# Attention denominator without the masked-key term, with a conditional second pass over all batches for extreme scores

A Trainium2 kernel in Tile, reviewed for correctness before it was run.

## The reference

~~~python
import numpy as np
import jax
import jax.numpy as jnp
def _softmax(x, axis=-1):
    return jax.nn.softmax(x, axis=axis)
def _gelu(x):
    return jax.nn.gelu(x, approximate=True)
def _silu(x):
    return jax.nn.silu(x)
def _sigmoid(x):
    return jax.nn.sigmoid(x)
def _layernorm(x, axis=-1, eps=1e-05):
    m = jnp.mean(x, axis=axis, keepdims=True)
    v = jnp.var(x, axis=axis, keepdims=True)
    return (x - m) / jnp.sqrt(v + eps)
def _scatter_add(tgt, idx, src, axis=0):
    return tgt.at[idx].add(src)
def _segment_sum(src, seg, n):
    return jax.ops.segment_sum(src, seg, n)
kernel_name = 'mk_prb_d1_jaxref_r4_87b623'
def setup_inputs(seed: int=0):
    np.random.seed(seed)
    _w = jnp.asarray
    def _L0_attn_setup():
        import jax, jax.numpy as jnp
        import numpy as np
        D_MODEL = 256
        N_HEADS = 16
        D_K = D_MODEL // N_HEADS
        SEQ = 1024
        BATCH = 2
        LOCAL_WINDOW = 128
        SCALE = 1.0 / float(np.sqrt(D_K))
        INIT = 1.0 / float(np.sqrt(D_MODEL))
        def _local_mask(seq_len: int) -> jnp.ndarray:
            i = jnp.arange(seq_len)[:, None]
            j = jnp.arange(seq_len)[None, :]
            return (j <= i) & (j >= i - LOCAL_WINDOW)
        key = jax.random.key(seed)
        ks = jax.random.split(key, 9)
        mk = lambda k: jax.random.normal(k, (D_MODEL, D_MODEL), dtype=jnp.float32) * INIT
        return {'x': jax.random.normal(ks[0], (BATCH, SEQ, D_MODEL), dtype=jnp.float32), 'Wq': mk(ks[1]), 'bq': jnp.zeros((D_MODEL,), jnp.float32), 'Wk': mk(ks[2]), 'bk': jnp.zeros((D_MODEL,), jnp.float32), 'Wv': mk(ks[3]), 'bv': jnp.zeros((D_MODEL,), jnp.float32), 'Wo': mk(ks[4]), 'bo': jnp.zeros((D_MODEL,), jnp.float32)}
    _L0_attn_in = _L0_attn_setup()
    def _L0_ffn_setup():
        import jax, jax.numpy as jnp
        import numpy as np
        E = 8
        H = 256
        M = 512
        K = 2
        SE = 1
        BSZ, SEQ = (2, 256)
        W_SCALE = 0.02
        key = jax.random.key(seed)
        ks = jax.random.split(key, 9)
        return {'x': jax.random.normal(ks[0], (BSZ, SEQ, H), jnp.float32), 'gate_w': jax.random.normal(ks[1], (E, H), jnp.float32) * W_SCALE, 'beta': jnp.zeros((E,), jnp.float32), 'gate_proj_w': jax.random.normal(ks[2], (E, H, M), jnp.float32) * W_SCALE, 'up_proj_w': jax.random.normal(ks[3], (E, H, M), jnp.float32) * W_SCALE, 'down_proj_w': jax.random.normal(ks[4], (E, M, H), jnp.float32) * W_SCALE, 'shared_gate_w': jax.random.normal(ks[5], (SE, H, M), jnp.float32) * W_SCALE, 'shared_up_w': jax.random.normal(ks[6], (SE, H, M), jnp.float32) * W_SCALE, 'shared_down_w': jax.random.normal(ks[7], (SE, M, H), jnp.float32) * W_SCALE}
    _L0_ffn_in = _L0_ffn_setup()
    _d = {'L0_attn_x': _L0_attn_in['x'], 'L0_attn_Wq': _L0_attn_in['Wq'], 'L0_attn_bq': _L0_attn_in['bq'], 'L0_attn_Wk': _L0_attn_in['Wk'], 'L0_attn_bk': _L0_attn_in['bk'], 'L0_attn_Wv': _L0_attn_in['Wv'], 'L0_attn_bv': _L0_attn_in['bv'], 'L0_attn_Wo': _L0_attn_in['Wo'], 'L0_attn_bo': _L0_attn_in['bo'], 'L0_ffn_gate_w': _L0_ffn_in['gate_w'], 'L0_ffn_beta': _L0_ffn_in['beta'], 'L0_ffn_gate_proj_w': _L0_ffn_in['gate_proj_w'], 'L0_ffn_up_proj_w': _L0_ffn_in['up_proj_w'], 'L0_ffn_down_proj_w': _L0_ffn_in['down_proj_w'], 'L0_ffn_shared_gate_w': _L0_ffn_in['shared_gate_w'], 'L0_ffn_shared_up_w': _L0_ffn_in['shared_up_w'], 'L0_ffn_shared_down_w': _L0_ffn_in['shared_down_w']}
    _x0 = _d['L0_attn_x']
    _d['L0_attn_x'] = jax.random.normal(jax.random.fold_in(jax.random.key(seed), 1), (16, 512, 256), dtype=_x0.dtype)
    del _x0
    return _d
def reference(L0_attn_x, L0_attn_Wq, L0_attn_bq, L0_attn_Wk, L0_attn_bk, L0_attn_Wv, L0_attn_bv, L0_attn_Wo, L0_attn_bo, L0_ffn_gate_w, L0_ffn_beta, L0_ffn_gate_proj_w, L0_ffn_up_proj_w, L0_ffn_down_proj_w, L0_ffn_shared_gate_w, L0_ffn_shared_up_w, L0_ffn_shared_down_w):
    def _L0_attn_ref(x, Wq, bq, Wk, bk, Wv, bv, Wo, bo):
        import jax, jax.numpy as jnp
        import numpy as np
        D_MODEL = 256
        N_HEADS = 16
        D_K = D_MODEL // N_HEADS
        SEQ = 1024
        BATCH = 2
        LOCAL_WINDOW = 128
        SCALE = 1.0 / float(np.sqrt(D_K))
        INIT = 1.0 / float(np.sqrt(D_MODEL))
        def _local_mask(seq_len: int) -> jnp.ndarray:
            i = jnp.arange(seq_len)[:, None]
            j = jnp.arange(seq_len)[None, :]
            return (j <= i) & (j >= i - LOCAL_WINDOW)
        B, S, _ = x.shape
        q = (x @ Wq.T + bq).reshape(B, S, N_HEADS, D_K)
        k = (x @ Wk.T + bk).reshape(B, S, N_HEADS, D_K)
        v = (x @ Wv.T + bv).reshape(B, S, N_HEADS, D_K)
        scores = jnp.einsum('bqhd,bkhd->bhqk', q, k) * SCALE
        mask = _local_mask(S)[None, None]
        scores = jnp.where(mask, scores, jnp.float32(-10000.0))
        attn = jax.nn.softmax(scores, axis=-1) + jnp.float32(1e-09)
        ctx = jnp.einsum('bhqk,bkhd->bqhd', attn, v).reshape(B, S, D_MODEL)
        return ctx @ Wo.T + bo
    def _L0_ffn_ref(x, gate_w, beta, gate_proj_w, up_proj_w, down_proj_w, shared_gate_w, shared_up_w, shared_down_w):
        import jax, jax.numpy as jnp
        import numpy as np
        E = 8
        H = 256
        M = 512
        K = 2
        SE = 1
        BSZ, SEQ = (2, 256)
        W_SCALE = 0.02
        B0, S0, H0 = x.shape
        xt = x.reshape(-1, H0)
        B = xt.shape[0]
        logits = xt @ gate_w.T
        _, idx = jax.lax.top_k(logits + beta, K)
        probs = jax.nn.sigmoid(jnp.take_along_axis(logits, idx, axis=-1))
        c = jnp.zeros((B, E), xt.dtype).at[jnp.arange(B)[:, None], idx].add(probs)
        g = jnp.einsum('bh,ehm->bem', xt, gate_proj_w)
        u = jnp.einsum('bh,ehm->bem', xt, up_proj_w)
        h = jax.nn.silu(g) * u
        eo = jnp.einsum('bem,emh->beh', h, down_proj_w)
        combined = jnp.einsum('beh,be->bh', eo, c)
        sg = jnp.einsum('bh,ehm->bem', xt, shared_gate_w)
        su = jnp.einsum('bh,ehm->bem', xt, shared_up_w)
        sh = jax.nn.silu(sg) * su
        shared_out = jnp.einsum('bem,emh->beh', sh, shared_down_w).sum(axis=1)
        return (combined + shared_out).reshape(B0, S0, H0)
    x = L0_attn_x
    xn = _layernorm(x, axis=-1)
    x = x + _L0_attn_ref(xn, L0_attn_Wq, L0_attn_bq, L0_attn_Wk, L0_attn_bk, L0_attn_Wv, L0_attn_bv, L0_attn_Wo, L0_attn_bo) + _L0_ffn_ref(xn, L0_ffn_gate_w, L0_ffn_beta, L0_ffn_gate_proj_w, L0_ffn_up_proj_w, L0_ffn_down_proj_w, L0_ffn_shared_gate_w, L0_ffn_shared_up_w, L0_ffn_shared_down_w)
    return x
_drawn_inputs = setup_inputs
def setup_inputs(seed=0):
    import zlib
    import numpy as np
    out = dict(_drawn_inputs(seed))
    spreads = {'L0_attn_bq': (0.0, 0.507),
     'L0_attn_bk': (0.0, 2.0),
     'L0_attn_bv': (0.0, 0.1),
     'L0_attn_bo': (0.0, 0.1),
     'L0_ffn_beta': (0.0, 0.654)}
    factors = {'L0_ffn_gate_w': 3.443,
     'L0_ffn_gate_proj_w': 2.948,
     'L0_ffn_up_proj_w': 2.922,
     'L0_ffn_down_proj_w': 2.916,
     'L0_ffn_shared_gate_w': 2.991,
     'L0_ffn_shared_up_w': 2.944,
     'L0_ffn_shared_down_w': 2.956}
    for name, (base, spread) in spreads.items():
        noise = np.random.default_rng([zlib.crc32(name.encode()), seed]).standard_normal(out[name].shape)
        drawn = base * np.exp(spread * noise) if base else spread * noise
        out[name] = jnp.asarray(drawn.astype(out[name].dtype))
    for name, factor in factors.items():
        out[name] = (out[name] * factor).astype(out[name].dtype)
    return out
~~~

## The kernel before

This version passed the check below.

~~~python
from contextlib import ExitStack, nullcontext
import concourse.bass as bass
import concourse.tile as tile
from concourse import mybir
from concourse.bass import ts
from concourse.masks import make_identity
from concourse._compat import with_exitstack
FP = mybir.dt.float32
I32 = mybir.dt.int32
AF = mybir.ActivationFunctionType
ALU = mybir.AluOpType
AX = mybir.AxisListType
B, S, D = 16, 512, 256
NH, DK = 16, 16
DA = DK + 1
E, M = 8, 512
P = 128
NT = S // P
TT = B * NT
KC = D // P
MC = M // P
NB = 2 * TT + E - 1
SCALE = 1.0 / DK**0.5
MASKED = -10000.0
FAR = -1.0e30
EVERY = 1.0e-9
EPS = 1.0e-5
LOW = -3.0e38
@with_exitstack
def block_kernel(ctx: ExitStack, tc: tile.TileContext, a: dict, out: bass.AP):
    nc = tc.nc
    PSUM = bass.MemoryType.PSUM
    const = ctx.enter_context(tc.tile_pool(name="const", bufs=1))
    one = ctx.enter_context(tc.tile_pool(name="one", bufs=1))
    two = ctx.enter_context(tc.tile_pool(name="two", bufs=2))
    three = ctx.enter_context(tc.tile_pool(name="three", bufs=3))
    six = ctx.enter_context(tc.tile_pool(name="six", bufs=6))
    eight = ctx.enter_context(tc.tile_pool(name="eight", bufs=8))
    dram = ctx.enter_context(tc.tile_pool(name="dram", bufs=1, space=bass.MemoryType.DRAM))
    ps_a = ctx.enter_context(tc.tile_pool(name="ps_a", bufs=5, space=PSUM))
    ps_b = ctx.enter_context(tc.tile_pool(name="ps_b", bufs=3, space=PSUM))
    def bank_a():
        return ps_a.tile([P, 512], FP, tag="a", name="a")
    def bank_b():
        return ps_b.tile([P, 512], FP, tag="b", name="b")
    xn_d = dram.tile([TT * P, D], FP, tag="xn_d", name="xn_d")
    xT_d = dram.tile([B, P, KC, S], FP, tag="xT_d", name="xT_d")
    acc_d = dram.tile([TT * P, D], FP, tag="acc_d", name="acc_d")
    y_d = dram.tile([NB * P, D], FP, tag="y_d", name="y_d")
    by_tile = lambda d, b: d[b * S : (b + 1) * S].rearrange("(t p) d -> p t d", p=P)
    WIDE = 2 * KC * M + MC * D
    def wide_tile(name):
        return three.tile([P, WIDE], FP, tag="w", name=name)
    NG = 3
    def load_x(bs):
        x_in = wide_tile("x_in").rearrange("p (b t d) -> p b t d", b=NG, d=D)
        for i, b in enumerate(bs):
            nc.sync.dma_start(
                out=x_in[:, i], in_=a["x"][b].rearrange("(t p) d -> p t d", p=P)
            )
        return {b: x_in[:, i] for i, b in enumerate(bs)}
    def load(name, shape, src):
        t = const.tile(shape, FP, tag=name, name=name)
        nc.sync.dma_start(out=t, in_=src)
        return t
    x_first = load_x([0])
    gw = load("gw", [P, KC, E], a["wv"][:, NH * DA :].rearrange("(c p) n -> p c n", p=P))
    beta = load("beta", [P, E], a["beta"].partition_broadcast(P))
    ident = const.tile([P, P], FP, tag="ident", name="ident")
    make_identity(nc, ident)
    ones = const.tile([P, P], FP, tag="ones", name="ones")
    nc.gpsimd.memset(ones, 1.0)
    masked = const.tile([P, 1], FP, tag="masked", name="masked")
    nc.gpsimd.memset(masked, MASKED)
    window = const.tile([P, 2, P], FP, tag="window", name="window")
    nc.gpsimd.memset(window, 0.0)
    nc.gpsimd.affine_select(
        out=window[:, 0], in_=window[:, 0], compare_op=ALU.is_ge, fill=FAR,
        base=0, pattern=[[1, P]], channel_multiplier=-1,
    )
    nc.gpsimd.affine_select(
        out=window[:, 1], in_=window[:, 1], compare_op=ALU.is_ge, fill=FAR,
        base=0, pattern=[[-1, P]], channel_multiplier=1,
    )
    out_prev = const.tile([P, P], FP, tag="out_prev", name="out_prev")
    nc.gpsimd.memset(out_prev, 1.0)
    nc.gpsimd.affine_select(
        out=out_prev, in_=out_prev, compare_op=ALU.is_gt, fill=0.0,
        base=0, pattern=[[1, P]], channel_multiplier=-1,
    )
    out_own = const.tile([P, P], FP, tag="out_own", name="out_own")
    nc.gpsimd.memset(out_own, 1.0)
    nc.gpsimd.affine_select(
        out=out_own, in_=out_own, compare_op=ALU.is_gt, fill=0.0,
        base=0, pattern=[[-1, P]], channel_multiplier=1,
    )
    def count(name, pattern, n, by=0, base=0):
        t = const.tile([P, n], FP, tag=name, name=name)
        nc.gpsimd.iota(
            t, pattern=pattern, base=base, channel_multiplier=by,
            allow_small_or_imprecise_dtypes=True,
        )
        return t
    lane = count("lane", [[1, P]], P)
    block_no = count("block_no", [[1, NB]], NB)
    token_no = count("token_no", [[P, TT]], TT, by=1)
    last_first = count("last_first", [[-1, E]], E, base=E)
    logits = const.tile([P, TT, E], FP, tag="logits", name="logits")
    def norm(xs):
        n = len(xs) * NT
        st = two.tile([P, NG * NT, 6], FP, tag="st", name="st")
        mv = two.tile([P, NG * NT, 2], FP, tag="mv", name="mv")
        for i, x_sb in enumerate(xs.values()):
            for t in range(NT):
                nc.vector.bn_stats(st[:, i * NT + t], x_sb[:, t])
                if t % 2:
                    yield
        for i in range(n):
            nc.vector.bn_aggr(mv[:, i], st[:, i])
        yield
        small = lambda name: two.tile([P, NG * NT], FP, tag=name, name=name)[:, :n]
        var, root, rstd, yy = small("var"), small("root"), small("rstd"), small("yy")
        nc.vector.tensor_scalar_add(var, mv[:, :n, 1], EPS)
        nc.scalar.activation(root, var, AF.Sqrt)
        yield
        nc.vector.reciprocal(rstd, root)
        nc.vector.tensor_mul(yy, rstd, rstd)
        nc.vector.tensor_mul(yy, yy, var)
        nc.vector.tensor_scalar(yy, yy, -0.5, 1.5, ALU.mult, ALU.add)
        nc.vector.tensor_mul(rstd, rstd, yy)
        yield
        for i, (b, x_sb) in enumerate(xs.items()):
            xn = two.tile([P, NT, D], FP, tag="xn", name="xn")
            for t in range(NT):
                j = i * NT + t
                nc.vector.tensor_scalar(
                    xn[:, t], x_sb[:, t], mv[:, j, 0:1], rstd[:, j : j + 1],
                    ALU.subtract, ALU.mult,
                )
                if t % 2:
                    yield
            nc.sync.dma_start(out=by_tile(xn_d, b), in_=xn)
            xT = two.tile([P, KC, S], FP, tag="xT_new", name="xT_new")
            for c in range(KC):
                tp = bank_a()
                for t in range(NT):
                    nc.tensor.transpose(tp[:, ts(t, P)], xn[:, t, ts(c, P)], ident)
                nc.scalar.copy(xT[:, c], tp)
            nc.sync.dma_start(out=xT_d[b], in_=xT)
            normed.add(b)
            yield
            pl = bank_b()
            for t in range(NT):
                for c in range(KC):
                    nc.tensor.matmul(
                        pl[:, ts(t, E)], lhsT=xT[:, c, ts(t, P)], rhs=gw[:, c],
                        start=c == 0, stop=c == KC - 1,
                    )
            nc.vector.tensor_copy(
                logits[:, ts(b, NT)], pl[:, : NT * E].rearrange("p (t e) -> p t e", t=NT)
            )
    normed = set()
    for _ in norm(x_first):
        pass
    def norms():
        groups = [range(b, min(b + NG, B)) for b in range(1, B, NG)]
        ahead = load_x(groups[0])
        for i in range(len(groups)):
            xs = ahead
            if i + 1 < len(groups):
                ahead = load_x(groups[i + 1])
            yield from norm(xs)
    wq = load("wq", [P, KC, D], a["wq"].rearrange("(c p) n -> p c n", p=P))
    wk = const.tile([P, KC, 2, P], FP, tag="wk", name="wk")
    for kc in range(KC):
        for j in range(4):
            c, s = j // 2, j % 2
            pick = lambda t: t.rearrange("p (r s d) -> p r s d", s=2, d=DK)[:, :, s]
            nc.sync.dma_start(out=pick(wk[:, kc, c]), in_=pick(a["wk"][ts(kc, P), j]))
    wv = load("wv", [P, KC, NH * DA], a["wv"][:, : NH * DA].rearrange("(c p) n -> p c n", p=P))
    bq = load("bq", [P, 2], a["bq"])
    bk_by = load("bk_by", [P, 4], a["bk"])
    bk = const.tile([P, 2], FP, tag="bk", name="bk")
    nc.vector.tensor_tensor(bk, bk_by[:, 0::2], bk_by[:, 1::2], ALU.add)
    bv = load("bv", [P, NH * DA], a["bv"].partition_broadcast(P))
    bo = load("bo", [P, D], a["bo"].partition_broadcast(P))
    wo = load("wo", [P, KC, D], a["wo"].rearrange("(c p) n -> p c n", p=P))
    def parts(t):
        n = KC * M
        return (
            t[:, :n].rearrange("p (c m) -> p c m", c=KC),
            t[:, n : 2 * n].rearrange("p (c m) -> p c m", c=KC),
            t[:, 2 * n :].rearrange("p (c n) -> p c n", c=MC),
        )
    shared_w = const.tile([P, WIDE], FP, tag="shared_w", name="shared_w")
    wg, wu, wd = parts(shared_w)
    def load_shared():
        for t, name in ((wg, "sg"), (wu, "su"), (wd, "sd")):
            nc.sync.dma_start(out=t, in_=a[name][0].rearrange("(c p) m -> p c m", p=P))
    slots = const.tile([P, TT, 2], I32, tag="slots", name="slots")
    prob = const.tile([P, 2, TT], FP, tag="prob", name="prob")
    expert = const.tile([P, NB], I32, tag="expert", name="expert")
    source = const.tile([P, NB], I32, tag="source", name="source")
    def wide(t):
        return t.unsqueeze(2).to_broadcast([P, TT, E])
    def every(t):
        return t.unsqueeze(1).to_broadcast([P, TT, E])
    def route():
        n = TT * E
        wide_a, wide_b = wide_tile("r_a"), wide_tile("r_b")
        pairs = wide_a[:, : 4 * n].rearrange("p (a k t e) -> p a k t e", a=2, k=2, e=E)
        flat, per = wide_a[:, 4 * n : 5 * n], wide_a[:, 5 * n :]
        upto, place = wide_b[:, :n], wide_b[:, n : 2 * n]
        small = wide_b[:, 2 * n : 3 * n].rearrange("p (a k t) -> p a k t", a=4, k=2)
        done = wide_b[:, 3 * n : 3 * n + NB * (E - 1)].rearrange("p (b e) -> p b e", e=E - 1)
        area, hots = pairs[:, 0], pairs[:, 1]
        score, work = area[:, 0], area[:, 1]
        nc.vector.tensor_tensor(score, logits, every(beta), ALU.add)
        pick = []
        chosen = small[:, 0]
        best = one.tile([P, TT], FP, tag="r_best", name="r_best")
        for k in range(2):
            nc.vector.tensor_reduce(best, score, AX.X, ALU.max)
            nc.vector.tensor_tensor(work, score, wide(best), ALU.is_equal)
            yield
            nc.vector.tensor_tensor(work, work, every(last_first), ALU.mult)
            nc.vector.tensor_reduce(best, work, AX.X, ALU.max)
            hot = hots[:, k]
            nc.vector.tensor_tensor(hot, every(last_first), wide(best), ALU.is_equal)
            yield
            nc.vector.tensor_tensor(work, hot, logits, ALU.mult)
            nc.vector.tensor_reduce(chosen[:, k], work, AX.X, ALU.add)
            if k == 0:
                nc.vector.scalar_tensor_tensor(score, hot, LOW, score, ALU.mult, ALU.add)
            pick.append(hot)
            yield
        nc.scalar.activation(prob, chosen, AF.Exp, scale=-1.0)
        nc.vector.tensor_scalar_add(prob, prob, 1.0)
        nc.vector.reciprocal(prob, prob)
        both = flat.rearrange("p (t e) -> p t e", e=E)
        nc.vector.tensor_tensor(both, pick[0], pick[1], ALU.add)
        before, total = bank_a(), bank_a()
        nc.tensor.matmul(before, lhsT=out_prev, rhs=flat, start=True, stop=True)
        nc.tensor.matmul(total, lhsT=ones, rhs=flat, start=True, stop=True)
        yield
        nc.vector.tensor_copy(
            per.rearrange("p (e t) -> p t e", e=E), total.rearrange("p (t e) -> p t e", e=E)
        )
        nc.vector.tensor_tensor_scan(
            upto, ones[:, 0:1].to_broadcast([P, E * TT]), per, 0.0, ALU.mult, ALU.add
        )
        by_expert = upto.rearrange("p (e t) -> p e t", e=E)
        ends = one.tile([P, 2, E], FP, tag="r_ends", name="r_ends")
        nc.vector.tensor_copy(ends[:, 0], by_expert[:, :, TT - 1])
        each = one.tile([P, E], FP, tag="r_each", name="r_each")
        nc.vector.tensor_copy(each, ends[:, 0])
        nc.vector.tensor_tensor(each[:, 1:], ends[:, 0, 1:], ends[:, 0, : E - 1], ALU.subtract)
        whole = one.tile([P, E], I32, tag="r_whole", name="r_whole")
        nc.vector.tensor_scalar_add(each, each, float(P - 1))
        nc.vector.tensor_copy(whole, each)
        nc.vector.tensor_scalar(
            whole, whole, 7, 7, ALU.logical_shift_right, ALU.logical_shift_left
        )
        nc.vector.tensor_copy(each, whole)
        nc.vector.tensor_tensor_scan(
            ends[:, 1], ones[:, 0:1].to_broadcast([P, E]), each, 0.0, ALU.mult, ALU.add
        )
        yield
        nc.vector.tensor_tensor(upto, upto, per, ALU.subtract)
        base = by_expert
        nc.vector.tensor_tensor(each[:, 1:], ends[:, 1, : E - 1], ends[:, 0, : E - 1], ALU.subtract)
        nc.vector.tensor_tensor(
            base[:, 1:], base[:, 1:],
            each[:, 1:].unsqueeze(2).to_broadcast([P, E - 1, TT]), ALU.add,
        )
        place = place.rearrange("p (t e) -> p t e", e=E)
        nc.vector.tensor_tensor(
            place, before.rearrange("p (t e) -> p t e", e=E),
            base.rearrange("p e t -> p t e"), ALU.add,
        )
        slot = small[:, 1]
        for k in range(2):
            yield
            nc.vector.tensor_tensor(work, pick[k], place, ALU.mult)
            nc.vector.tensor_reduce(slot[:, k], work, AX.X, ALU.add)
        yield
        nc.vector.tensor_copy(slots, slot.rearrange("p k t -> p t k"))
        part = one.tile([P, 2, TT, 2], I32, tag="r_part", name="r_part")
        nc.vector.tensor_single_scalar(part[:, 0], slots, 7, op=ALU.logical_shift_right)
        nc.vector.tensor_single_scalar(part[:, 1], slots, P - 1, op=ALU.bitwise_and)
        where = small[:, 2:].rearrange("p a k t -> p a (k t)").rearrange(
            "p a (t k) -> p a t k", k=2
        )
        nc.vector.tensor_copy(where, part)
        first = one.tile([P, NB], FP, tag="r_first", name="r_first")
        nc.vector.tensor_scalar_mul(first, block_no, float(P))
        nc.vector.tensor_tensor(
            done, ends[:, 1, : E - 1].unsqueeze(1).to_broadcast([P, NB, E - 1]),
            first.unsqueeze(2).to_broadcast([P, NB, E - 1]), ALU.is_le,
        )
        yield
        nc.vector.tensor_reduce(first, done, AX.X, ALU.add)
        nc.vector.tensor_copy(expert, first)
        yield
        found = bank_b()
        ready = []
        def add_ready():
            for t, k, hot_l, hot_b in ready:
                nc.tensor.matmul(
                    found[:, :NB], lhsT=hot_l, rhs=hot_b,
                    start=t == 0 and k == 0, stop=t == TT - 1 and k == 1,
                )
            ready.clear()
        for t in range(TT):
            pairs_of = []
            for k in range(2):
                hot_l = six.tile([P, P], FP, tag="hot_l", name="hot_l")
                nc.vector.tensor_scalar(
                    hot_l, lane, where[:, 1, t, k : k + 1], None, ALU.is_equal
                )
                hot_b = six.tile([P, NB], FP, tag="hot_b", name="hot_b")
                nc.vector.tensor_scalar(
                    hot_b, block_no, where[:, 0, t, k : k + 1], token_no[:, t : t + 1],
                    ALU.is_equal, ALU.mult,
                )
                pairs_of.append((t, k, hot_l, hot_b))
            add_ready()
            ready.extend(pairs_of)
            if t % 2:
                yield
        add_ready()
        nc.vector.tensor_copy(source, found[:, :NB])
    def spread(qT, t):
        for h in range(NH // 2):
            rows = slice(DK * h, DK * (h + 1))
            nc.sync.dma_start(
                out=spreads[t % 2].rearrange("p (c h) q -> p c h q", c=2)[rows, :, h],
                in_=qT[rows, :, ts(t, P)],
            )
    def project(b, into):
        xT = xT_of.pop(b)
        qT = two.tile([P, 2, S], FP, tag="qT", name="qT")
        kT = two.tile([P, 2, S], FP, tag="kT", name="kT")
        for i in range(4):
            pp = bank_a()
            for c in range(KC):
                w = wq[:, c, ts(i, P)] if i < 2 else wk[:, c, i - 2]
                nc.tensor.matmul(pp, lhsT=w, rhs=xT[:, c], start=c == 0, stop=c == KC - 1)
            if i < 2:
                nc.vector.tensor_scalar_add(qT[:, i], pp, bq[:, i : i + 1])
                if i == 1:
                    spread(qT, 0)
                    spread(qT, 1)
            else:
                nc.scalar.activation(
                    kT[:, i - 2], pp, AF.Identity, bias=bk[:, i - 2 : i - 1]
                )
            yield
        v = one.tile([P, NT, NH * DA], FP, tag="v", name="v")
        for t in range(NT):
            pv = bank_b()
            n = NH * DA
            for c in range(KC):
                nc.tensor.matmul(
                    pv[:, :n], lhsT=xT[:, c, ts(t, P)], rhs=wv[:, c],
                    start=c == 0, stop=c == KC - 1,
                )
            nc.vector.tensor_tensor(v[:, t], pv[:, :n], bv, ALU.add)
        yield
        vsum = one.tile([P, NH * DA], FP, tag="vsum", name="vsum")
        nc.gpsimd.tensor_tensor(vsum, v[:, 0], v[:, 1], ALU.add)
        for t in range(2, NT):
            nc.gpsimd.tensor_tensor(vsum, vsum, v[:, t], ALU.add)
        into.update(xT=xT, qT=qT, kT=kT, v=v, vsum=vsum)
        yield
    def attention(w):
        qT, kT, v = w["qT"], w["kT"], w["v"]
        vall = one.tile([P, NH, DA], FP, tag="vall", name="vall")
        def sum_values():
            pall = bank_b()
            nc.tensor.matmul(pall[:, : NH * DA], lhsT=ones, rhs=w["vsum"], start=True, stop=True)
            nc.scalar.mul(vall.rearrange("p h d -> p (h d)"), pall[:, : NH * DA], EVERY)
        ctxT = one.tile([P, KC, S], FP, tag="ctxT", name="ctxT")
        av, nmax, probs, probsT = {}, {}, {}, {}
        def scores(t, i):
            n0 = 0 if t else 1
            nk = (2 - n0) * P
            keys = slice((t - 1 + n0) * P, (t + 1) * P)
            if i == 0:
                nmax[t] = two.tile([P, NH], FP, tag="nmax", name="nmax")
            ps = bank_a().rearrange("p (s k) -> p s k", s=2)[:, :, :nk]
            for s in range(2):
                nc.tensor.matmul(
                    ps[:, s], lhsT=spreads[t % 2][:, 2 * i + s], rhs=kT[:, i // 4, keys],
                    start=True, stop=True,
                )
            if i == NH // 2 - 1 and t + 2 < NT:
                spread(qT, t + 2)
            pr = three.tile([P, 2, 2 * P], FP, tag="probs", name="probs")
            mask = window[:, n0:].rearrange("p a k -> p (a k)")
            for s in range(2):
                h = 2 * i + s
                nc.vector.tensor_tensor_reduce(
                    out=pr[:, s, :nk], in0=ps[:, s], in1=mask, scale=-SCALE,
                    scalar=-MASKED, op0=ALU.add, op1=ALU.min,
                    accum_out=nmax[t][:, h : h + 1],
                )
                nc.scalar.activation(
                    pr[:, s, :nk], pr[:, s, :nk], AF.Exp,
                    bias=nmax[t][:, h : h + 1], scale=-1.0,
                )
            probs[t, i] = pr
        def turn(t, i):
            nb = 2 if t else 1
            pr = probs.pop((t, i))
            tp = bank_a()
            for s in range(2):
                for k in range(nb):
                    nc.tensor.transpose(
                        tp[:, ts(s * nb + k, P)], pr[:, s, ts(k, P)], ident
                    )
            pT = three.tile([P, 4, P], FP, tag="probsT", name="probsT")
            to, n = pT.rearrange("p a q -> p (a q)"), 2 * nb * P
            if i % 2:
                nc.vector.tensor_copy(to[:, :n], tp[:, :n])
            else:
                nc.scalar.copy(to[:, :n], tp[:, :n])
            probsT[t, i] = pT
        def values(t, i):
            nb = 2 if t else 1
            if i == 0:
                av[t] = bank_b()
            pT = probsT.pop((t, i))
            for s in range(2):
                h = 2 * i + s
                for k in range(nb):
                    nc.tensor.matmul(
                        av[t][:, ts(h, DA)], lhsT=pT[:, s * nb + k],
                        rhs=v[:, t - nb + 1 + k, ts(h, DA)],
                        start=k == 0, stop=k == nb - 1,
                    )
        def finish(t):
            po = bank_b()
            for k in range(NT):
                w = out_own if k == t else out_prev if k == t - 1 else ones
                nc.tensor.matmul(
                    po[:, : NH * DA], lhsT=w, rhs=v[:, k], start=k == 0, stop=k == NT - 1
                )
            far = two.tile([P, NH], FP, tag="far", name="far")
            nc.scalar.activation(far, nmax[t], AF.Exp, bias=masked)
            tot = two.tile([P, NH, DA], FP, tag="tc", name="tot")
            nc.vector.tensor_tensor(
                tot, po[:, : NH * DA].rearrange("p (h d) -> p h d", h=NH),
                far.unsqueeze(2).to_broadcast([P, NH, DA]), ALU.mult,
            )
            nc.vector.tensor_tensor(
                tot, av.pop(t)[:, : NH * DA].rearrange("p (h d) -> p h d", h=NH), tot, ALU.add
            )
            rden = two.tile([P, NH], FP, tag="rden", name="rden")
            nc.vector.reciprocal(rden, tot[:, :, DK])
            cx = two.tile([P, NH, DK], FP, tag="cx", name="cx")
            nc.vector.tensor_tensor(
                cx, tot[:, :, :DK], rden.unsqueeze(2).to_broadcast([P, NH, DK]), ALU.mult
            )
            nc.vector.tensor_tensor(cx, cx, vall[:, :, :DK], ALU.add)
            return cx
        def turn_ctx(t, cx):
            tp = bank_b()
            flat = cx.rearrange("p h d -> p (h d)")
            for c in range(KC):
                nc.tensor.transpose(tp[:, ts(c, P)], flat[:, ts(c, P)], ident)
            nc.vector.tensor_copy(
                ctxT[:, :, ts(t, P)], tp[:, : KC * P].rearrange("p (c q) -> p c q", c=KC)
            )
        units = [(t, i) for t in range(NT) for i in range(NH // 2)]
        later = {}
        for u in range(len(units) + 7):
            if u < len(units):
                scores(*units[u])
            if 0 <= u - 2 < len(units):
                turn(*units[u - 2])
            if 0 <= u - 3 < len(units):
                t, i = units[u - 3]
                values(t, i)
                if i == NH // 2 - 1:
                    later[u + 3] = (t, finish(t))
            if u == 5:
                sum_values()
            if u in later:
                turn_ctx(*later.pop(u))
            yield
        assert not later
        w["ctxT"] = ctxT
    def gated(h, pg, pu):
        nc.scalar.activation(h, pg, AF.Tanh, scale=0.5)
        nc.vector.scalar_tensor_tensor(h, h, 1.0, pg, ALU.add, ALU.mult)
        nc.vector.scalar_tensor_tensor(h, h, 0.5, pu, ALU.mult, ALU.mult)
    def gate_up(xT):
        whole = two.tile([P, MC, S], FP, tag="h", name="h")
        h = [whole[:, m] for m in range(MC)]
        for m in range(MC):
            pg, pu = bank_a(), bank_a()
            for wt, ps in ((wg, pg), (wu, pu)):
                for c in range(KC):
                    nc.tensor.matmul(
                        ps, lhsT=wt[:, c, ts(m, P)], rhs=xT[:, c],
                        start=c == 0, stop=c == KC - 1,
                    )
                    if c < KC - 1 or wt is wg:
                        yield
            gated(h[m], pg, pu)
            yield
        return h
    def add_product(acc, t, parts):
        po = bank_b()
        for n, (l, r) in enumerate(parts):
            nc.tensor.matmul(
                po[:, :D], lhsT=l, rhs=r, start=n == 0, stop=n == len(parts) - 1
            )
            if n == MC // 2 - 1:
                yield
        nc.vector.tensor_tensor(acc[:, t], po[:, :D], acc[:, t], ALU.add)
    def load_turned(b):
        xT = two.tile([P, KC, S], FP, tag="xT", name="xT")
        nc.sync.dma_start(out=xT, in_=xT_d[b])
        return xT
    summed = set()
    def load_sums(b):
        acc = three.tile([P, NT, D], FP, tag="acc", name="acc")
        if b in summed:
            nc.sync.dma_start(out=acc, in_=by_tile(acc_d, b))
            return acc
        nc.sync.dma_start(out=acc, in_=by_tile(a["x"].rearrange("b s d -> (b s) d"), b))
        nc.gpsimd.tensor_tensor(
            acc, acc, bo.unsqueeze(1).to_broadcast([P, NT, D]), ALU.add
        )
        summed.add(b)
        return acc
    def early(b):
        assert b not in summed or b in put_out
        xT, acc = load_turned(b), load_sums(b)
        h = yield from gate_up(xT)
        for t in range(NT):
            yield from add_product(acc, t, [(h[m][:, ts(t, P)], wd[:, m]) for m in range(MC)])
            yield
        nc.sync.dma_start(out=by_tile(acc_d, b), in_=acc)
        shared_done.add(b)
    shared_done = set()
    def output(b, w):
        assert b not in summed or b in shared_done
        ctxT = w["ctxT"]
        acc = load_sums(b)
        last = fill_done and b in shared_done
        if last:
            adding = add_routed(b, acc)
            next(adding)
        for t in range(NT):
            for _ in add_product(acc, t, [(ctxT[:, c, ts(t, P)], wo[:, c]) for c in range(KC)]):
                pass
        if last:
            for _ in adding:
                pass
            nc.sync.dma_start(out=by_tile(out.rearrange("b s d -> (b s) d"), b), in_=acc)
            finished.add(b)
        else:
            nc.sync.dma_start(out=by_tile(acc_d, b), in_=acc)
            put_out.add(b)
    put_out, finished = set(), set()
    def experts():
        gathered, turned, weights, hidden, made, sums = {}, {}, {}, {}, {}, {}
        issued = [None]
        def fetch_weights(i):
            t = wide_tile("w")
            with tc.issue_after(issued[0].ins) if issued[0] else nullcontext():
                e = nc.sync.value_load(expert[0:1, i : i + 1], min_val=0, max_val=E - 1)
                for t_part, name in zip(parts(t), ("gp", "up", "dp")):
                    issued[0] = nc.sync.dma_start(
                        out=t_part,
                        in_=a[name][bass.ds(e, 1)].rearrange("o (c p) m -> p (o c) m", p=P),
                    )
            weights[i] = parts(t)
        def gather(i):
            g = three.tile([P, D], FP, tag="xg", name="xg")
            nc.gpsimd.indirect_dma_start(
                out=g, out_offset=None, in_=xn_d,
                in_offset=bass.IndirectOffsetOnAxis(ap=source[:, i : i + 1], axis=0),
            )
            gathered[i] = g
        def turn(i):
            g = gathered.pop(i)
            tp = bank_b()
            for c in range(KC):
                nc.tensor.transpose(tp[:, ts(c, P)], g[:, ts(c, P)], ident)
            gT = two.tile([P, KC, P], FP, tag="xgT", name="xgT")
            nc.scalar.copy(gT.rearrange("p c q -> p (c q)"), tp[:, : KC * P])
            turned[i] = gT
        def half_hidden(i, which, half):
            if i not in hidden:
                hidden[i] = bank_a(), bank_a()
            for m in range(half * MC // 2, (half + 1) * MC // 2):
                for c in range(KC):
                    nc.tensor.matmul(
                        hidden[i][which][:, ts(m, P)],
                        lhsT=weights[i][which][:, c, ts(m, P)], rhs=turned[i][:, c],
                        start=c == 0, stop=c == KC - 1,
                    )
        def gate(i):
            turned.pop(i)
            h = two.tile([P, M], FP, tag="hr", name="hr")
            gated(h, *hidden.pop(i))
            made[i] = h
        def half_down(i, half):
            if half == 0:
                sums[i] = bank_b()
            po = sums[i]
            for m in range(half * MC // 2, (half + 1) * MC // 2):
                nc.tensor.matmul(
                    po[:, :D], lhsT=made[i][:, ts(m, P)], rhs=weights[i][2][:, m],
                    start=m == 0, stop=m == MC - 1,
                )
            if half == 1:
                y = three.tile([P, D], FP, tag="y", name="y")
                nc.scalar.copy(y, sums.pop(i)[:, :D])
                nc.sync.dma_start(out=y_d[ts(i, P)], in_=y)
                del made[i], weights[i]
        for i in range(2):
            fetch_weights(i)
            gather(i)
        turn(0)
        for i in range(NB + 1):
            if i + 2 < NB:
                gather(i + 2)
                fetch_weights(i + 2)
            if i < NB:
                half_hidden(i, 0, 0)
                yield
                half_hidden(i, 0, 1)
                yield
                half_hidden(i, 1, 0)
                yield
                half_hidden(i, 1, 1)
                gate(i)
                yield
            if i + 1 < NB:
                turn(i + 1)
            if i >= 1:
                half_down(i - 1, 0)
                yield
                half_down(i - 1, 1)
                yield
    def add_routed(b, acc):
        n0 = b * NT
        got = {}
        def fetch(t):
            for k in range(2):
                y = eight.tile([P, D], FP, tag="yg", name="yg")
                nc.gpsimd.indirect_dma_start(
                    out=y, out_offset=None, in_=y_d,
                    in_offset=bass.IndirectOffsetOnAxis(ap=slots[:, n0 + t, k : k + 1], axis=0),
                )
                got[t, k] = y
        def add(t):
            for k in range(2):
                nc.vector.scalar_tensor_tensor(
                    acc[:, t], got.pop((t, k)), prob[:, k, n0 + t : n0 + t + 1], acc[:, t],
                    ALU.mult, ALU.add,
                )
        for t in range(NT):
            fetch(t)
            if t % 2:
                yield
                yield
        for t in range(NT):
            add(t)
            yield
    def final(b):
        acc = load_sums(b)
        yield from add_routed(b, acc)
        nc.sync.dma_start(out=by_tile(out.rearrange("b s d -> (b s) d"), b), in_=acc)
        finished.add(b)
    def background():
        yield from norms()
        yield from route()
    def filling():
        b = 0
        while not routed:
            while b not in normed:
                yield None
            yield from early(b)
            b += 1
        yield from experts()
        all_routed.append(True)
        rest = set(range(b, B))
        while rest:
            ahead = [b for b in rest if b > now[0]]
            behind = [b for b in rest if b in put_out]
            if not ahead + behind:
                yield None
                continue
            b = max(ahead) if ahead else min(behind)
            rest.discard(b)
            yield from early(b)
        fill_done.append(True)
    def endings():
        while len(finished) < B:
            ready = sorted((put_out & shared_done) - finished) if all_routed else []
            if ready:
                yield from final(ready[0])
            else:
                yield None
    all_routed, fill_done, now = [], [], [0]
    load_shared()
    xT_of = {0: load_turned(0)}
    spreads = [const.tile([P, NH, P], FP, tag=f"spread{i}", name="spread") for i in range(2)]
    for t in spreads:
        nc.gpsimd.memset(t, 0.0)
    routed = []
    behind, fill = background(), filling()
    steps = NT * NH // 2 + 4
    pace, owed = (NB * 6 + B * 24) / (B * steps - 8), 0.0
    ends = endings()
    for b in range(B):
        now[0] = b
        w = {}
        for _ in project(b, w):
            pass
        for n, _ in enumerate(attention(w)):
            if not routed:
                for _ in range(2 if n % 4 == 0 else 1):
                    if next(behind, routed) is routed:
                        routed.append(True)
                        break
            if n == 8 and b + 1 < B:
                xT_of[b + 1] = load_turned(b + 1)
            if n < steps:
                owed += pace
                while owed >= 1:
                    owed -= 1
                    next(fill, None)
            for _ in range(2):
                next(ends, None)
        output(b, w)
    for _ in fill:
        pass
    for _ in ends:
        pass
def _laid_out(i):
    import numpy as np
    f = np.float32
    heads = lambda w: np.asarray(w).T.reshape(D, NH, DK)
    wk = np.zeros((D, 2, 2, 4, 2, DK), f)
    bk = np.zeros((2, 2, 4, 2, DK), f)
    k_w = heads(i["L0_attn_Wk"]).reshape(D, 2, 4, 2, DK)
    k_b = np.asarray(i["L0_attn_bk"]).reshape(2, 4, 2, DK)
    for s in range(2):
        wk[:, :, s, :, s] = k_w[:, :, :, s]
        bk[:, s, :, s] = k_b[:, :, s]
    wv = np.zeros((D, NH, DA), f)
    wv[:, :, :DK] = heads(i["L0_attn_Wv"])
    bv = np.ones((NH, DA), f)
    bv[:, :DK] = np.asarray(i["L0_attn_bv"]).reshape(NH, DK)
    return {
        "x": i["L0_attn_x"],
        "wq": np.asarray(i["L0_attn_Wq"]).T,
        "bq": np.asarray(i["L0_attn_bq"]).reshape(2, P).T,
        "wk": wk.reshape(D, 4, P),
        "bk": bk.reshape(4, P).T,
        "wv": np.concatenate(
            [wv.reshape(D, NH * DA), np.asarray(i["L0_ffn_gate_w"]).T], axis=1
        ),
        "bv": bv.reshape(NH * DA),
        "wo": np.asarray(i["L0_attn_Wo"]).T,
        "bo": i["L0_attn_bo"],
        "beta": i["L0_ffn_beta"],
        "gp": i["L0_ffn_gate_proj_w"],
        "up": i["L0_ffn_up_proj_w"],
        "dp": i["L0_ffn_down_proj_w"],
        "sg": i["L0_ffn_shared_gate_w"],
        "su": i["L0_ffn_shared_up_w"],
        "sd": i["L0_ffn_shared_down_w"],
    }
def kernel(**inputs):
    import numpy as np
    import concourse.bacc as bacc
    from concourse.bass_utils import run_bass_kernel_spmd
    nc = bacc.Bacc("TRN2", target_bir_lowering=False, num_devices=1)
    arrays, args = {}, {}
    for name, value in _laid_out(inputs).items():
        v = np.ascontiguousarray(value)
        arrays[f"in_{name}"] = v
        args[name] = nc.dram_tensor(
            f"in_{name}", v.shape, mybir.dt.from_np(v.dtype), kind="ExternalInput"
        ).ap()
    out = nc.dram_tensor("out_0", (B, S, D), FP, kind="ExternalOutput").ap()
    with tile.TileContext(nc) as tc:
        block_kernel(tc, args, out)
    r = run_bass_kernel_spmd(nc, [arrays], core_ids=[0])
    return r.results[0]["out_0"]
~~~

## The change

The masked keys weigh exp(-10000 - max), which is zero in fp32 unless a row's largest score is itself near -10000. The main pass therefore drops the extra matmuls, exponential and adds in `finish` and normalises straight from the PSUM sums. Every row's negated maximum is kept in one `maxima` tile. At the end the kernel reduces that tile to one flag, and under `tc.If` it recomputes attention, shared expert and output for all batches with the full term. The `h` tile goes to one buffer to make room.

~~~diff
--- before.py
+++ after.py
@@ -25,8 +25,9 @@
 FAR = -1.0e30
 EVERY = 1.0e-9
 EPS = 1.0e-5
 LOW = -3.0e38
+FAINT = -9000.0
 @with_exitstack
 def block_kernel(ctx: ExitStack, tc: tile.TileContext, a: dict, out: bass.AP):
     nc = tc.nc
     PSUM = bass.MemoryType.PSUM
@@ -370,11 +371,12 @@
         vsum = one.tile([P, NH * DA], FP, tag="vsum", name="vsum")
         nc.gpsimd.tensor_tensor(vsum, v[:, 0], v[:, 1], ALU.add)
         for t in range(2, NT):
             nc.gpsimd.tensor_tensor(vsum, vsum, v[:, t], ALU.add)
-        into.update(xT=xT, qT=qT, kT=kT, v=v, vsum=vsum)
-        yield
-    def attention(w):
+        into.update(b=b, xT=xT, qT=qT, kT=kT, v=v, vsum=vsum)
+        yield
+    maxima = const.tile([P, TT, NH], FP, tag="maxima", name="maxima")
+    def attention(w, every_key=False):
         qT, kT, v = w["qT"], w["kT"], w["v"]
         vall = one.tile([P, NH, DA], FP, tag="vall", name="vall")
         def sum_values():
             pall = bank_b()
@@ -386,9 +388,9 @@
             n0 = 0 if t else 1
             nk = (2 - n0) * P
             keys = slice((t - 1 + n0) * P, (t + 1) * P)
             if i == 0:
-                nmax[t] = two.tile([P, NH], FP, tag="nmax", name="nmax")
+                nmax[t] = maxima[:, w["b"] * NT + t]
             ps = bank_a().rearrange("p (s k) -> p s k", s=2)[:, :, :nk]
             for s in range(2):
                 nc.tensor.matmul(
                     ps[:, s], lhsT=spreads[t % 2][:, 2 * i + s], rhs=kT[:, i // 4, keys],
@@ -439,32 +441,35 @@
                         rhs=v[:, t - nb + 1 + k, ts(h, DA)],
                         start=k == 0, stop=k == nb - 1,
                     )
         def finish(t):
-            po = bank_b()
-            for k in range(NT):
-                w = out_own if k == t else out_prev if k == t - 1 else ones
-                nc.tensor.matmul(
-                    po[:, : NH * DA], lhsT=w, rhs=v[:, k], start=k == 0, stop=k == NT - 1
-                )
-            far = two.tile([P, NH], FP, tag="far", name="far")
-            nc.scalar.activation(far, nmax[t], AF.Exp, bias=masked)
-            tot = two.tile([P, NH, DA], FP, tag="tc", name="tot")
-            nc.vector.tensor_tensor(
-                tot, po[:, : NH * DA].rearrange("p (h d) -> p h d", h=NH),
-                far.unsqueeze(2).to_broadcast([P, NH, DA]), ALU.mult,
-            )
-            nc.vector.tensor_tensor(
-                tot, av.pop(t)[:, : NH * DA].rearrange("p (h d) -> p h d", h=NH), tot, ALU.add
-            )
+            tot = av.pop(t)[:, : NH * DA].rearrange("p (h d) -> p h d", h=NH)
+            if every_key:
+                tot = add_masked(t, tot)
             rden = two.tile([P, NH], FP, tag="rden", name="rden")
             nc.vector.reciprocal(rden, tot[:, :, DK])
             cx = two.tile([P, NH, DK], FP, tag="cx", name="cx")
             nc.vector.tensor_tensor(
                 cx, tot[:, :, :DK], rden.unsqueeze(2).to_broadcast([P, NH, DK]), ALU.mult
             )
             nc.vector.tensor_tensor(cx, cx, vall[:, :, :DK], ALU.add)
             return cx
+        def add_masked(t, seen):
+            po = bank_b()
+            for k in range(NT):
+                w = out_own if k == t else out_prev if k == t - 1 else ones
+                nc.tensor.matmul(
+                    po[:, : NH * DA], lhsT=w, rhs=v[:, k], start=k == 0, stop=k == NT - 1
+                )
+            far = two.tile([P, NH], FP, tag="far", name="far")
+            nc.scalar.activation(far, nmax[t], AF.Exp, bias=masked)
+            tot = two.tile([P, NH, DA], FP, tag="tc", name="tot")
+            nc.vector.tensor_tensor(
+                tot, po[:, : NH * DA].rearrange("p (h d) -> p h d", h=NH),
+                far.unsqueeze(2).to_broadcast([P, NH, DA]), ALU.mult,
+            )
+            nc.vector.tensor_tensor(tot, seen, tot, ALU.add)
+            return tot
         def turn_ctx(t, cx):
             tp = bank_b()
             flat = cx.rearrange("p h d -> p (h d)")
             for c in range(KC):
@@ -495,9 +500,9 @@
         nc.scalar.activation(h, pg, AF.Tanh, scale=0.5)
         nc.vector.scalar_tensor_tensor(h, h, 1.0, pg, ALU.add, ALU.mult)
         nc.vector.scalar_tensor_tensor(h, h, 0.5, pu, ALU.mult, ALU.mult)
     def gate_up(xT):
-        whole = two.tile([P, MC, S], FP, tag="h", name="h")
+        whole = one.tile([P, MC, S], FP, tag="h", name="h")
         h = [whole[:, m] for m in range(MC)]
         for m in range(MC):
             pg, pu = bank_a(), bank_a()
             for wt, ps in ((wg, pg), (wu, pu)):
@@ -743,8 +748,30 @@
     for _ in fill:
         pass
     for _ in ends:
         pass
+    top = one.tile([P, 1], FP, tag="top", name="top")
+    nc.vector.tensor_reduce(top, maxima.rearrange("p t h -> p (t h)"), AX.X, ALU.max)
+    row = bank_b()
+    nc.tensor.transpose(row[:1, :P], top, ident)
+    nc.vector.tensor_reduce(top[:1], row[:1, :P], AX.X, ALU.max)
+    nc.vector.tensor_single_scalar(top[:1], top[:1], -FAINT, op=ALU.is_ge)
+    again = one.tile([1, 1], I32, tag="again", name="again")
+    nc.vector.tensor_copy(again, top[:1])
+    with tc.If(nc.values_load(again, min_val=0, max_val=1) > 0):
+        for b in range(B):
+            xT_of[b] = load_turned(b)
+            w = {}
+            for step in project(b, w), attention(w, every_key=True):
+                for _ in step:
+                    pass
+            summed.discard(b)
+            put_out.discard(b)
+            finished.discard(b)
+            shared_done.discard(b)
+            for _ in early(b):
+                pass
+            output(b, w)
 def _laid_out(i):
     import numpy as np
     f = np.float32
     heads = lambda w: np.asarray(w).T.reshape(D, NH, DK)
~~~

## The check

The check is the build for the chip, then a run in the instruction-level simulator with its race detector on. The run must end, and the outputs must be finite and agree with the reference within bounds. The ways it can end:

A. it passes
B. a data race: two accesses to the same memory (SBUF, PSUM or DRAM) that nothing orders, a PSUM bank conflict among them
C. a semaphore race: a wait that different increments can meet, or an increment or clear that is not ordered with a wait and can change what the wait sees
D. deadlock or hang: instructions wait on each other for ever, whether the build finds the cycle, the simulator stops, or the run times out
E. NaN or inf turns up in an output or on the way
F. wrong values: finite, but they differ from the reference by more than the check allows
G. a read of memory that was never written or still holds another tile's data, or an access out of bounds
H. the build refuses the kernel: no space, an operand or instruction that the hardware rules do not allow, or a check of the builder such as low-precision accumulation
I. the chip stops the program with an error

## The review, before the run

**The branch (least trust).** The flag path is `tensor_reduce` to `top` [128,1], a PE transpose into `row[:1, :P]`, a reduce into `top[:1]`, `is_ge` 9000, then a copy to the int32 tile `again`.
- The transpose has K=128, M=1 and N=128, with a 128×128 identity, in fp32 throughout. Only row 0 of the bank is written and only row 0 is read.
- Overwriting `top[:1]` after the transpose has read it is a tracked write-after-read.
- `nc.values_load(again, min_val=0, max_val=1)` receives 0 or 1. The kernel already uses the single-engine form on `expert`.
- What stays open is the builder: whether this call accepts the whole tile, and how a large `If` body balances its semaphores when it is skipped. Tile owns those semaphores; no line here sets one by hand.

**Is the branch taken?** `nmax` is min(10000, -scaled scores), so it is the negated row maximum. With normalised x, weights of scale 1/16 and key biases of spread 2, scores are tens at most. 9000 is never reached, so the body is built but not run.

**Body as built.**
- `for step in project(b, w), attention(w, every_key=True)` creates both generators early. `attention` reads `w["qT"]` only at its first step, after `project` has filled `w`.
- The four discards satisfy the assertion in `early`, which then adds `b` to `summed` and `shared_done`, so the assertion in `output` holds.
- `fill_done` is set by then, so `output` adds the routed part and writes `out`. `y_d`, `slots`, `prob` and `xT_d` still hold their values.
- `yg` needs 4×2 = 8 buffers and has 8.
- In `ps_b`, `av[t]` and the `po` of `add_masked` are live together; `av[t+1]` starts one unit later. Three banks suffice.

**maxima.** It holds TT×NH = 64×16 floats. `w["b"] * NT + t` with `h = 2*i + s` covers all 1024 columns once, so the final reduce reads nothing unwritten. Each column is written by the DVE `accum_out` and read by the ACT bias, as before. The tile is const, so no slot is reused. `w` inside `scores` is the parameter of `attention`; the local `w` in `add_masked` does not shadow it.

**PSUM in finish.** `tot` is now the `av` bank itself. `reciprocal` reads `tot[:, :, DK]`, and the `cx` multiply takes one PSUM input and one SBUF input. That respects the limit in the Trainium skill's PSUM page of one PSUM tensor input per VectorE instruction. All 16×17 columns are written once the last value matmul of tile t is done. The bank is freed after `cx`, and it no longer waits on another `ps_b` tile as the old `tot` did, so bank pressure falls.

**h with one buffer.** A new `h` is first written by Tanh in `gated`. The slot is held by the previous `h`, whose readers are the `add_product` matmuls, all earlier in the code. While Tanh waits, `pg` and `pu` hold two of the five `ps_a` banks; scores and turns still have three. The awaited matmuls need only a `ps_b` bank. The holders of those banks (`av`, `found`, a half-done `po`) finish without needing the new `h`. No cycle, only less overlap.

**Space.** `h` gives back 4×512×4 = 8192 bytes per partition and `nmax` a little more. `maxima` takes 4096, `top` and `again` about 64. The net use falls, so a kernel that fitted still fits.

**Races.** `out` could be written twice only if the body ran. `acc_d`, `xT_d` and `y_d` are Tile DRAM tiles. The main pass gains no untracked access.

**Numerics.** The dropped term is `po * far` with far = exp(nmax - 10000). Below the threshold this is at most exp(-1000), exactly 0 in fp32, so the earlier version added zero on these inputs. The 1e-9 term stays in `vall`. The denominator includes the maximum's own exp(0) = 1, so the reciprocal is finite.

Chances: A 0.79, B 0.02, C 0.03, D 0.05, E 0.01, F 0.02, G 0.01, H 0.06, I 0.01.

Forecast: A.

## The result

The version passed the check.

## An earlier try

An earlier version of this change was refused by the build:

~~~text
AssertionError: tensor_tensor on nc.gpsimd: max with in0 dt.float32, in1 dt.float32 and out dt.float32 has no Pool-engine datapath: with a floating-point out the Pool engine runs only pow, or add, subtract and mult on floating-point inputs (neuron-cc: NCC_IBIR766 "the Pool engine only supports pow/add/subtract/mult for float TensorTensor", or NCC_IXCG966 / NCC_IXCG083 when in0 is a 32- or 64-bit integer); use nc.vector.tensor_tensor
  line 826, in kernel: block_kernel(tc, args, out)
  line 735, in block_kernel: for n, _ in enumerate(attention(w)):
  line 494, in attention: later[u + 3] = (t, finish(t))
  line 450, in finish: nc.gpsimd.tensor_tensor(least, least, nmax[t], ALU.max)
~~~

From that version to this one:

~~~diff
--- before.py
+++ after.py
@@ -372,10 +372,9 @@
         nc.gpsimd.tensor_tensor(vsum, v[:, 0], v[:, 1], ALU.add)
         for t in range(2, NT):
             nc.gpsimd.tensor_tensor(vsum, vsum, v[:, t], ALU.add)
-        into.update(xT=xT, qT=qT, kT=kT, v=v, vsum=vsum)
-        yield
-    least = const.tile([P, NH], FP, tag="least", name="least")
-    nc.gpsimd.memset(least, LOW)
+        into.update(b=b, xT=xT, qT=qT, kT=kT, v=v, vsum=vsum)
+        yield
+    maxima = const.tile([P, TT, NH], FP, tag="maxima", name="maxima")
     def attention(w, every_key=False):
         qT, kT, v = w["qT"], w["kT"], w["v"]
         vall = one.tile([P, NH, DA], FP, tag="vall", name="vall")
@@ -390,7 +389,7 @@
             nk = (2 - n0) * P
             keys = slice((t - 1 + n0) * P, (t + 1) * P)
             if i == 0:
-                nmax[t] = two.tile([P, NH], FP, tag="nmax", name="nmax")
+                nmax[t] = maxima[:, w["b"] * NT + t]
             ps = bank_a().rearrange("p (s k) -> p s k", s=2)[:, :, :nk]
             for s in range(2):
                 nc.tensor.matmul(
@@ -446,8 +445,6 @@
             tot = av.pop(t)[:, : NH * DA].rearrange("p (h d) -> p h d", h=NH)
             if every_key:
                 tot = add_masked(t, tot)
-            else:
-                nc.gpsimd.tensor_tensor(least, least, nmax[t], ALU.max)
             rden = two.tile([P, NH], FP, tag="rden", name="rden")
             nc.vector.reciprocal(rden, tot[:, :, DK])
             cx = two.tile([P, NH, DK], FP, tag="cx", name="cx")
@@ -504,7 +501,7 @@
         nc.vector.scalar_tensor_tensor(h, h, 1.0, pg, ALU.add, ALU.mult)
         nc.vector.scalar_tensor_tensor(h, h, 0.5, pu, ALU.mult, ALU.mult)
     def gate_up(xT):
-        whole = two.tile([P, MC, S], FP, tag="h", name="h")
+        whole = one.tile([P, MC, S], FP, tag="h", name="h")
         h = [whole[:, m] for m in range(MC)]
         for m in range(MC):
             pg, pu = bank_a(), bank_a()
@@ -753,7 +750,7 @@
     for _ in ends:
         pass
     top = one.tile([P, 1], FP, tag="top", name="top")
-    nc.vector.tensor_reduce(top, least, AX.X, ALU.max)
+    nc.vector.tensor_reduce(top, maxima.rearrange("p t h -> p (t h)"), AX.X, ALU.max)
     row = bank_b()
     nc.tensor.transpose(row[:1, :P], top, ident)
     nc.vector.tensor_reduce(top[:1], row[:1, :P], AX.X, ALU.max)
~~~

## Which parts matter

Each of these was run through the same check:

- the change without its part at lines 390 to 390 (from `nmax[t] = two.tile([P, NH], FP, tag="nmax", name="nmax")`) of the kernel before: was refused by the build ("  line 822, in kernel: with tile.TileContext(nc) as tc:")

## Why

**What the arithmetic drops.** `tensor_tensor_reduce` with `scale=-SCALE`, `scalar=-MASKED` and `op1=ALU.min` leaves in `nmax` the smaller of 10000 and the negated row maximum. The removed term was scaled by `nc.scalar.activation(far, nmax[t], AF.Exp, bias=masked)`, which is exp(nmax - 10000). For nmax below 9000 that is under exp(-1000), which is 0 in fp32. With the drawn inputs, scores should lie far inside that bound. The old kernel therefore added zero, and the outputs agree as before.

**The denominator.** `bv = np.ones((NH, DA), f)` together with a zero weight column makes `v[..., DK]` equal to one. `tot[:, :, DK]` is then the sum of the exponentials, and the row's largest key adds exp(0) = 1. The reciprocal is finite without the extra term. It would stop being safe only where every visible score of a row falls below -10000, so that the cap replaces the row maximum; the flag, set from 9000 up, is meant to catch such rows.

**PSUM operands.** `tot` is now the `av` bank. The reciprocal and the `cx` multiply each take one PSUM tensor. `add_masked` first moves `po` into an SBUF `tot` and only then adds `seen`. Adding `seen` to `po` directly would give VectorE two PSUM inputs, and the PSUM page says that the second is read as zeros (not run).

**`maxima`.** The line `nmax[t] = maxima[:, w["b"] * NT + t]` is its only way of being filled. Sixteen batches, four tiles and sixteen heads give 1024 columns, each written once in the main pass, and the final reduce reads all of them. With line 390 left as it was before, the version was refused by the build. The printed text names only the line `with tile.TileContext(nc) as tc:`, which fits a failure at the exit of the context, and not the reason. The likely reason is that `maxima` is then read but has no writer, so it never receives a slot. Lack of space is less likely, since `h` gives back 8192 bytes per partition and `maxima` takes 4096.

**The running maximum.** The earlier try kept `least` with `nc.gpsimd.tensor_tensor(least, least, nmax[t], ALU.max)`. The build refused it, because the Pool engine has no floating-point max in `tensor_tensor`. Keeping every maximum and reducing once with `nc.vector.tensor_reduce` needs no such instruction.

**One buffer for `h`.** The next `h` is first written in `gated`. Its slot is freed by the `add_product` matmuls of the previous `h`, which come earlier in code order and need, beside their inputs, a `ps_b` bank. They do not wait on the later Tanh, so no cycle forms. The passing run shows that the build and the simulator found none.

**The branch.** `again` is 0 or 1, which fits `min_val=0, max_val=1`, and the build accepted `values_load` and the `If` body. `summed.discard(b)` satisfies the assertion in `early` while the body is traced, and `early` then adds `b` to `shared_done`, which satisfies the one in `output`.

**Not settled.** No printed run shows whether the branch was taken; by the rough count in the hindsight section below, no run had scores near -10000. The flag's value in such a case, and the results of the second pass, are not run. The earlier try kept `h` in two buffers, but it had no `maxima` tile and was refused at the Pool instruction, so nothing shows whether `maxima` fits beside two.

## On a chip

The pass leaves open how the large conditional body and its register load behave and what they cost on a chip, and whether the second pass is right there; nothing shown covers this. The Trainium skill's PSUM page says that two engines on one bank and quadrant at once raise an error, so the ordering of the `av` bank, now held through `cx`, still rests on the generated semaphores.

## The review in hindsight

The forecast was right. The step that decided it was the bound "at most exp(-1000), exactly 0 in fp32", which makes the removed term a zero on these inputs. It was joined to the count that the `maxima` index "covers all 1024 columns once, so the final reduce reads nothing unwritten". The run without the line-390 part fits that second point: once the tile loses its writer, the build refuses the kernel, though the printed text does not give the reason.

The one-buffer `h` was closed properly by asking what holds the slot and whether the holder needs anything the waiter has.

One step was thinner than the rest. "Scores are tens at most" was stated with no sum behind it, and "built but not run" rests on it. A rough count supports it: with biases of spread 0.507 and 2.0 on projections near unit variance, sixteen products scaled by 0.25 give a spread of about 2.5. The largest share of doubt outside A, 0.06 for a refusal by the builder over `values_load` and the `If` body, was fair, since no line of the kernel before used either.

## What to carry to other kernels

When a term is dropped because it underflows, work out the bound in the output dtype and check that what remains of the denominator cannot reach zero. When per-tile results move into one collecting tile, count that every column is written before the read at the end; with the filling line removed here, the build refused the kernel. Before placing an elementwise operation on the Pool engine, check that it has it: float max in `tensor_tensor` was refused here, and the maximum is now taken by a reduce on VectorE. A guarded fallback that the test inputs do not reach is checked only as far as the build.
